# A change to a kernel

A Trainium2 kernel in raw Bass. Each change is traced through the code before it is run; then its result is given, and at the end why.

## The inputs

The reference program's inputs, by name, type and shape:

~~~text
L0_attn_a_x: float32 [2, 2048, 256]
L0_attn_a_w_qkv: float32 [256, 768]
L0_attn_a_w_out: float32 [256, 256]
L0_attn_a_pos_bias: float32 [44, 16]
L0_attn_a_scale_embed: float32 [44, 16]
L0_attn_a_if_gain: float32 [16]
L0_attn_b_Wqkv: float32 [256, 768]
L0_attn_b_Wo: float32 [256, 256]
L0_ffn_W1: float32 [8, 1024, 256]
L0_ffn_b1: float32 [8, 1024]
L0_ffn_W2: float32 [8, 256, 1024]
L0_ffn_b2: float32 [8, 256]
~~~

## The kernel

This version passes the check below. Parts that the changes do not touch are left out, as marked.

~~~python
from contextlib import ExitStack
import numpy as np
import concourse.bass as bass
from concourse import mybir
F32 = mybir.dt.float32
BF16 = mybir.dt.bfloat16
ALU = mybir.AluOpType
ACT = mybir.ActivationFunctionType
AX_X = mybir.AxisListType.X
P = 128
BATCH, T, C = 2, 2048, 256
H, HD = 16, 16
KC = C // P
CH = 512
NCH = T // CH
TILES = CH // P
# ... lines 17 to 19 left out
PAD = 384
GRP, HG = 4, H // 4
SLOT = 32
INTER = 1024
NG = 8
# ... lines 25 to 58 left out
def fold_ffn(nc, W1, W2T, b1, b2, mt_d, bc_d):
    OC = INTER // P
    with ExitStack() as ctx:
        sb = lambda n, s, d: ctx.enter_context(nc.sbuf_tensor(n, s, d))
        sem = lambda n: ctx.enter_context(nc.semaphore(n))
# ... lines 64 to 69 left out
        ps = ctx.enter_context(nc.psum_tensor("fold_ps", [P, 2, 4, CH], F32))
# ... lines 71 to 85 left out
        def _(pe):
            pe.wait_ge(start, 1)
            pe.sem_inc(mm_done, 2)
            with pe.Fori(0, NG // 2) as i:
                for s in range(2):
# ... lines 91 to 96 left out
                    for k in range(OC):
                        last = pe.matmul(ps[0:1, s, 2, 0:C], b1s[:, s, k:k + 1], w2[:, s, k, :],
# ... lines 99 to 101 left out
        def _(dve):
# ... lines 103 to 105 left out
            with dve.Fori(0, NG // 2) as i:
                for s in range(2):
# ... lines 108 to 110 left out
                    dve.tensor_tensor(bc[:, s], ps[0:1, s, 2, 0:C], b2s[:, s], ALU.add).then_inc(evac, 1)
        @block.scalar
        def _(act):
# ... lines 114 to 121 left out
            act.wait_ge(stored, 64 + 32 * NG + 32)
class LayerNorm:
    def __init__(self, sb, sem, PS, ones, spread, eps):
        self.PS, self.ones, self.spread, self.eps = PS, ones, spread, eps
# ... lines 126 to 129 left out
        self.xn = sb("xn", [P, KC, CH], F32)
        (self.mean_ps, self.centered, self.squared, self.var_ps, self.sd_ready, self.rs_ready, self.rs_ps,
         self.xn_ready) = (sem(n) for n in ("mean_ps", "centered", "squared", "var_ps", "sd_ready", "rs_ready",
# ... lines 133 to 135 left out
    def mean(self, pe, banks, x):
        for k in range(KC):
            mm = pe.matmul(self.PS[:, banks[0], :], self.ones[:, :], x[:, k, :], start=(k == 0), stop=(k == KC - 1))
        mm.then_inc(self.mean_ps, 1)
# ... lines 140 to 145 left out
    def var(self, pe, n, banks):
        pe.wait_ge(self.squared, n)
        for k in range(KC):
            for q in range(TILES):
                mm = pe.matmul(self.PS[SLOT * q:SLOT * (q + 1), banks[1], 0:P], self.ones[:, 0:SLOT],
                               self.sq[:, k, q * P:(q + 1) * P], start=(k == 0), stop=(k == KC - 1))
        mm.then_inc(self.var_ps, 1)
    def root(self, act, n, banks):
        act.wait_ge(self.var_ps, n)
        act.activation(self.sd[:, :], self.PS[:, banks[1], 0:P], ACT.Sqrt, bias=self.eps[:, 0:1]).then_inc(self.sd_ready, 1)
# ... lines 156 to 158 left out
    def back(self, pe, n, banks):
        pe.wait_ge(self.rs_ready, n)
        for q in range(TILES):
            mm = pe.matmul(self.PS[:, banks[0], q * P:(q + 1) * P], self.spread[:, q, :], self.rs[:, :],
                           start=True, stop=True)
        mm.then_inc(self.rs_ps, 1)
    def normalise(self, dve, n, banks):
        dve.wait_ge(self.rs_ps, n)
        dve.tensor_tensor(self.xn[:, :, :], self.xm[:, :, :], self.wide(banks[0]), ALU.mult).then_inc(self.xn_ready, 1)
def local_stage(nc, I, D):
    with ExitStack() as ctx:
        sb = lambda n, s, d: ctx.enter_context(nc.sbuf_tensor(n, s, d))
        sem = lambda n: ctx.enter_context(nc.semaphore(n))
        PS = ctx.enter_context(nc.psum_tensor("PSa", [P, 8, CH], F32))
        TP = PS[:, 3, :].bitcast(BF16).rearrange("p (h t) -> p h t", h=8)
        ones = sb("ones", [P, P], F32)
        spread = sb("spread", [P, TILES, P], F32)
# ... lines 176 to 179 left out
        wqkv = sb("wqkv", [P, KC, 3 * C], F32)
        wo = sb("wo", [P, HG, C], F32)
        wqkv_b = sb("wqkv_b", [P, KC, 3 * C], F32)
        wrot = sb("wrot", [P, KC, 2 * C], F32)
        hmask = sb("hmask", [P, 8], F32)
# ... lines 185 to 191 left out
        xh = sb("xh", [P, KC, CH], F32)
        xc = sb("xc", [P, KC, CH], F32)
        cosc = sb("cosc", [P, CH], F32)
        sinc = sb("sinc", [P, CH], F32)
        mtc = sb("mtc", [P, KC, C], F32)
        bcc = sb("bcc", [P, KC], F32)
        qT = sb("qT", [P, KC, CH], F32)
        kT = sb("kT", [P, KC, PAD + T], F32)
# ... lines 200 to 203 left out
        red = sb("red", [P, 4, H], F32)
        attn = sb("attn", [P, H, J], F32)
        rest = sb("rest", [P, H, NEAR], F32)
        parts = sb("parts", [P, H, PARTS, NEAR], BF16)
# ... lines 208 to 217 stand in the diff
        rope_b = sb("rope_b", [P, CH], F32)
# ... lines 219 to 224 stand in the diff
        bias_ready, rope_done = sem("bias_ready"), sem("rope_done")
        x_stored, vb_stored = sem("x_stored"), sem("vb_stored")
        qk_ps, qk_sb, v_ps, v_sb = sem("qk_ps"), sem("qk_sb"), sem("v_ps"), sem("v_sb")
        prod_d_ready, prod_d_used = sem("prod_d_ready"), sem("prod_d_used")
        prod_p_ready, prod_p_used = sem("prod_p_ready"), sem("prod_p_used")
        sc_sb, l_ps, lg_ready = sem("sc_sb"), sem("l_ps"), sem("lg_ready")
        lg_shifted, exp_ready, attn_ready = sem("lg_shifted"), sem("exp_ready"), sem("attn_ready")
        part_cast, rest_ready, parts_ready = sem("part_cast"), sem("rest_ready"), sem("parts_ready")
        tp_ps, tp_sb, sp_ps, a_sb = sem("tp_ps"), sem("tp_sb"), sem("sp_ps"), sem("a_sb")
        far_step, far_ready, pv_ps, o_sb = sem("far_step"), sem("far_ready"), sem("pv_ps"), sem("o_sb")
        y_ps, ffn_ps, x_updated, dve_step = sem("y_ps"), sem("ffn_ps"), sem("x_updated"), sem("dve_step")
        qkb_ps, qkb_read, rope_cast, rope_rest, qparts_ready = (
            sem("qkb_ps"), sem("qkb_read"), sem("rope_cast"), sem("rope_rest"), sem("qparts_ready"))
        qparts_stored = [sem("qparts_stored0"), sem("qparts_stored1")]
        vb_ps, vb_sb = sem("vb_ps"), sem("vb_sb")
        ln = LayerNorm(sb, sem, PS, ones, spread, eps)
        xn, xn_ready = ln.xn, ln.xn_ready
        HEAD_BANKS, TAIL_BANKS = (0, 1), (4, 5)
        head_ln = lambda h: h * 3 + 1
# ... lines 244 to 262 stand in the diff
                const(pbias[:, c], I["pos_bias"][:, 8 * c:8 * c + 8].partition_broadcast(P))
            sp.wait_ge(filled, 1)
            for h in range(8):
                const(se_t[HD * h:HD * (h + 1), :], I["se_t"])
            for j in range(GRP):
                for g in range(HG):
                    const(wo[SLOT * j:SLOT * j + HD, g, :],
                          I["wo"][HD * (GRP * g + j):HD * (GRP * g + j + 1), :])
            sp.wait_ge(filled, 2)
# ... lines 272 to 278 stand in the diff
                sp.dma_start(xc[:, :, :], I["xT"][:, cols].rearrange("(k p) t -> p k t", p=P)).then_inc(tail_ld, 16)
                sp.dma_start(cosc[:, :], I["cosT"][:, cols]).then_inc(tail_ld, 16)
                sp.dma_start(sinc[:, :], I["sinT"][:, cols]).then_inc(tail_ld, 16)
                sp.dma_start(mtc[:, :, :], D["mt_d"][s].rearrange("(k p) n -> p k n", p=P)).then_inc(tail_ld, 16)
                sp.dma_start(bcc[:, :], D["bc_d"][s].rearrange("(k p) -> p k", p=P),
                             allow_slow_non_contiguous=True).then_inc(tail_ld, 16)
            def tail_stores(s):
                cols = bass.ds(s * CH, CH)
                sp.wait_ge(x_updated, s * 2 + 2)
                sp.dma_start(D["x_d"][:, cols].rearrange("(k p) t -> p k t", p=P), xc[:, :, :]).then_inc(x_stored, 16)
                sp.wait_ge(vb_sb, s * 2 + 2)
                sp.dma_start(D["vb_d"][cols, :].rearrange("(k p) n -> p k n", p=P),
                             vb[:, :, :, :].rearrange("p k h d -> p k (h d)")).then_inc(vb_stored, 16)
            with sp.Fori(0, BATCH) as b:
                with sp.Fori(0, NCH) as n:
# ... lines 294 to 296 left out
                    sp.dma_start(D["v_d"][b, bass.ds(n * CH + PAD, CH), :].rearrange("(k p) n -> p k n", p=P),
                                 vnew[:, :, :, :].rearrange("p k h d -> p k (h d)")).then_inc(v_stored, 16)
                    sp.wait_ge(v_stored, it * 16 + 16)
                    sp.dma_start(v7[:, :, :, :].rearrange("p k h d -> p k (h d)"),
                                 D["v_d"][b, bass.ds(n * CH, CH + PAD), :].rearrange("(k p) n -> p k n", p=P)).then_inc(v_ld, 16)
                    sp.dma_start(v96[:, :, :, :].rearrange("p k h d -> p k (h d)"),
                                 D["v_d"][b, bass.ds(n * CH + PAD - 96, CH), :].rearrange("(k p) n -> p k n", p=P)).then_inc(v_ld, 16)
                    sp.wait_ge(ln.centered, head_ln(it))
                    sp.dma_start(xh[:, :, :], I["xT"][:, bass.ds(it * CH + 2 * CH, CH)]
                                 .rearrange("(k p) t -> p k t", p=P)).then_inc(head_ld, 16)
                    tail_stores(it)
            tail_loads(NG)
            tail_stores(NG)
            sp.wait_ge(pad_stored, 16 * BATCH)
            sp.wait_ge(x_stored, 16 * (NG + 1))
            for u in range(2):
                sp.wait_ge(qparts_stored[u], 32 * (NG + 1))
            sp.wait_ge(vb_stored, 16 * (NG + 1))
        @block.gpsimd
        def _(pool):
            pool.memset(wo[:, :, :], 0.0)
            pool.memset(ones[:, :], 1.0 / C).then_inc(filled, 1)
# ... lines 319 to 325 stand in the diff
            pool.wait_ge(filled, 4)
            pool.memset(vb[:, :, :, HD:HD + 1], 1.0).then_inc(filled, 1)
            pool.wait_ge(const_ld, 16 * N_CONST)
            pool.tensor_scalar(se_w[:, :], se_t[:, :], HD ** -0.5, HD ** -0.5, ALU.mult, ALU.add).then_inc(made, 1)
            pool.wait_ge(made, 1)
            for r in range(4):
                view = sj[:, :, :].rearrange("p (a r) (s h) -> p a r s h", r=4, s=4)[:, :, r, r, :]
                w = se_w[:, :].rearrange("p (a r) -> p a r", r=4)[:, :, r]
                pool.tensor_tensor(view, w.unsqueeze(2).broadcast_to([P, J // 4, 8]),
                                   hmask[:, :].unsqueeze(1).broadcast_to([P, J // 4, 8]), ALU.mult).then_inc(made, 1)
            def bias_of(t, tile):
                pool.wait_ge(lg_ready, t * 2)
                for c in range(KC):
                    mask = vmask[:, bass.ds(tile, 1), :].rearrange("p a j -> p (a j)").unsqueeze(2).broadcast_to([P, J, 8])
                    pool.tensor_tensor(bias[:, c], pbias[:, c], mask, ALU.add).then_inc(bias_ready, 1)
            with pool.Fori(0, BATCH) as b:
                with pool.Fori(0, NCH) as n:
# ... lines 343 to 346 left out
                    for m, (c, bank, r, g) in enumerate(PRODUCTS):
                        if ON_POOL[m]:
                            if k >= RING:
                                pool.wait_ge(prod_p_used, it * N_POOL + (k - RING + 1))
                            off = OFFSETS[BANK_J * bank + 4 * g + r]
                            pool.tensor_tensor(prod_p[:, k % RING, :], qT[:, c, :],
                                               kT[:, c, bass.ds(n * CH + (PAD - off), CH)], ALU.mult).then_inc(prod_p_ready, 1)
                            k += 1
                    pool.wait_ge(v_ld, it * 32 + 32)
                    for u in range(TILES):
                        t = it * TILES + u
                        if u < TILES - 1:
                            bias_of(t + 1, n * TILES + (u + 1))
                        pool.wait_ge(attn_ready, t + 1)
                        if u >= 2:
# ... lines 362 to 380 stand in the diff
                if u >= 2:
                    pe.wait_ge(qk_sb, h * 4 + (u - 1))
                for k in range(KC):
                    mm = pe.matmul(PS[:, u % 2, :], wqkv[:, k, u * P:(u + 1) * P], xn[:, k, :],
                                   start=(k == 0), stop=(k == KC - 1))
                mm.then_inc(qk_ps, 1)
            def head_v(h, s):
                if s % 2 == 0:
                    pe.wait_ge(qk_sb, h * 4 + (3 + s // 2))
                for k in range(KC):
                    mm = pe.matmul(PS[:, s // 2, (s % 2) * C:(s % 2 + 1) * C], xn[:, k, s * P:(s + 1) * P],
                                   wqkv[:, k, 2 * C:3 * C], start=(k == 0), stop=(k == KC - 1))
                mm.then_inc(v_ps, 1)
            def tail(s, step, i):
                if step == "y":
                    if i == 0:
                        pe.wait_ge(o_sb, s * TILES)
                    m, g = i // HG, i % HG
                    mm = pe.matmul(PS[:, 2 + m, :], wo[:, g, m * P:(m + 1) * P], oT[:, g, :],
                                   start=(g == 0), stop=(g == HG - 1))
                    if g == HG - 1:
                        mm.then_inc(y_ps, 1)
                elif step == "mean":
                    pe.wait_ge(x_updated, s * 2 + (1 + i))
                    ln.mean(pe, TAIL_BANKS, xc)
                elif step == "var":
                    ln.var(pe, tail_ln(s, i), TAIL_BANKS)
                elif step == "back":
                    ln.back(pe, tail_ln(s, i), TAIL_BANKS)
                elif step == "ffn":
# ... lines 411 to 417 stand in the diff
                elif step == "qk":
                    u, half, k = i // 4, i // 2 % 2, i % 2
                    if i == 0:
# ... lines 421 to 433 stand in the diff
                if c == 0 and u == 0:
                    pe.wait_ge(sc_sb, it * 6 + 6)
                    pe.wait_ge(qkb_read, it * 4 + 3)
                else:
                    pe.wait_ge(lg_ready, (it * TILES + u) * 2 + c)
                for bank, nj in enumerate(BANKS):
                    mrows = 8 * nj
                    tr = pe.transpose(PS[:, 2, bank * P:bank * P + mrows],
                                      sc[0:mrows, 3 * c + bank, u * P:(u + 1) * P], ident[0:mrows, 0:mrows])
                tr.then_inc(l_ps, 1)
            def weights_to_offsets(t, half):
                if half == 0:
                    pe.wait_ge(parts_ready, t + 1)
                pe.wait_ge(tp_sb, t * 2 + half)
                for h in range(8):
                    tr = pe.transpose(TP[0:PARTS * NEAR, h, :],
                                      parts[:, 8 * half + h].rearrange("p s j -> p (s j)"), identb[:, :])
                tr.then_inc(tp_ps, 1)
            def head(h):
                ln.mean(pe, HEAD_BANKS, xh)
                ln.var(pe, head_ln(h), HEAD_BANKS)
                ln.back(pe, head_ln(h), HEAD_BANKS)
                for u in range(4):
                    head_qk(h, u)
                for s in range(TILES):
# ... lines 459 to 464 stand in the diff
                    kd = kp = 0
                    for m, (c, bank, r, g) in enumerate(PRODUCTS):
                        unit = c * len(BANKS) + bank
# ... lines 468 to 489 left out
                    for u in range(TILES):
                        t = it * TILES + u
                        for half in range(2):
                            weights_to_offsets(t, half)
                            if u < TILES - 1:
                                scores_to_tokens(it, u + 1, half)
                        if u == TILES - 1:
                            ln.back(pe, head_ln(it + 1), HEAD_BANKS)
                        pe.wait_ge(tp_sb, t * 2 + 2)
                        for q in range(6):
# ... lines 500 to 508 stand in the diff
                                mm = pe.matmul(PS[:, 4 + q % 3, (tt - first) * H:(tt - first + 1) * H],
                                               band[:, a:a + P], parts_t[:, :, tt], start=True, stop=True)
                            mm.then_inc(sp_ps, 1)
                        if u == 0:
                            pe.wait_ge(head_ld, it * 16 + 32)
                            ln.mean(pe, HEAD_BANKS, xh)
# ... lines 515 to 521 left out
                            pe.wait_ge(v_ld, it * 32 + 32)
                        pe.wait_ge(far_ready, t + 1)
                        pe.wait_ge(o_sb, t)
                        for g in range(HG):
# ... lines 526 to 532 stand in the diff
                                        pe.matmul(out[:, 0:NEAR - 1], v7[:, u + 2, h, :], a1[:, h, :], start=False, stop=False)
                                    else:
                                        mm = pe.matmul(out, far[:, u % 2, h, :], ident[:, :], start=False, stop=True)
                        mm.then_inc(pv_ps, 1)
# ... lines 537 to 541 left out
            for m in range(END + 1):
                for step, i in steps_at(PE_TAIL, m):
                    tail(NG, step, i)
        @block.scalar
        def _(act):
            act.wait_ge(filled, 5)
            QKD = [D["q_d"], D["k_d"]]
            def head_out(h, col, u):
                act.wait_ge(qk_ps, h * 4 + (u + 1))
                dst = qT[:, u, :] if u < 2 else kT[:, u - 2, bass.ds(col, CH)]
# ... lines 552 to 558 stand in the diff
                act.wait_ge(prod_p_used, it * N_POOL + SUMMED[unit][1])
                rows = 8 * BANKS[unit % 3]
                act.copy(sc[0:rows, unit, :], PS[0:rows, unit % 2, :]).then_inc(sc_sb, 1)
            def tail(s, step, i):
# ... lines 563 to 566 left out
                elif step == "cast":
                    act.wait_ge(rope_rest, s * 8 + 2 * i + 1)
                    act.copy(qparts[:, i % 2, 0, :], rope_q[:, :]).then_inc(rope_cast, 1)
                    act.wait_ge(rope_rest, s * 8 + 2 * i + 2)
                    act.copy(qparts[:, i % 2, 1, :], rope_a[:, :]).then_inc(rope_cast, 1)
                elif step == "store":
# ... lines 573 to 584 stand in the diff
                for c in range(KC):
                    e = act.activation(attn[:, 8 * c:8 * c + 8, :], lg[:, c].rearrange("p j h -> p h j"), ACT.Exp)
                e.then_inc(exp_ready, 1)
            def casts(t):
                act.wait_ge(attn_ready, t + 1)
                act.wait_ge(tp_ps, t * 2)
                act.copy(parts[:, :, 0, :], attn[:, :, 0:NEAR]).then_inc(part_cast, 1)
                act.wait_ge(rest_ready, t + 1)
                act.copy(parts[:, :, 1, :], rest[:, :, :]).then_inc(part_cast, 1)
            def band_out(t, q):
                act.wait_ge(sp_ps, t * 6 + (q + 1))
                nt = 32 if q < 5 else NEAR - 1 - 32
                dst = a0[:, :, 32 * q:32 * q + 32] if q < 4 else a1[:, :, 32 * (q - 4):32 * (q - 4) + nt]
                act.copy(dst, PS[:, 4 + q % 3, 0:nt * H].rearrange("p (t h) -> p h t", h=H)).then_inc(a_sb, 1)
            ln.square(act, 1)
            ln.root(act, 1, HEAD_BANKS)
            for u in range(4):
                head_out(0, PAD, u)
            act.wait_ge(pad_stored, 16 * BATCH)
            for s in range(2):
                head_v_out(0, s)
            with act.Fori(0, BATCH) as b:
                with act.Fori(0, NCH) as n:
                    it = b * NCH + n
                    next_col = act.snap(((n + 1) & (NCH - 1)) * CH + PAD)
                    for m in range(END):
                        for step, i in steps_at(ACT_TAIL, m):
                            if step == "scores":
                                scores_out(it, i)
# ... lines 614 to 623 stand in the diff
                        for q in range(6):
                            band_out(t, q)
                            if q == 1 and u < TILES - 1:
                                exponentials(t + 1)
# ... lines 628 to 638 left out
                        act.copy(oT[:, :, u * P:(u + 1) * P],
                                 PS[:, 7, :].rearrange("p (g t) -> p g t", g=HG)).then_inc(o_sb, 1)
                    head_out(it + 1, next_col, 2)
                    head_out(it + 1, next_col, 3)
                    act.wait_ge(v_stored, it * 16 + 16)
                    for s in range(2):
                        head_v_out(it + 1, s)
            for m in range(END):
# ... lines 647 to 660 stand in the diff
                ln.normalise(dve, head_ln(h), HEAD_BANKS)
            def tail(s, step, i):
                if step == "add":
                    dve.wait_ge(tail_ld, s * TAIL_LOADS + TAIL_LOADS)
                    dve.wait_ge(y_ps, s * 2 + 2)
                    dve.tensor_tensor(xc[:, :, :], xc[:, :, :], PS[:, 2:2 + KC, :], ALU.add).then_inc(x_updated, 1)
                elif step == "center":
                    ln.center(dve, tail_ln(s, i), TAIL_BANKS, xc)
                elif step == "inverse":
                    ln.inverse(dve, tail_ln(s, i))
                elif step == "normalise":
                    if i == 0:
                        dve.wait_ge(v_ps, s * 4 + 4)
                    ln.normalise(dve, tail_ln(s, i), TAIL_BANKS)
# ... lines 675 to 685 stand in the diff
                    dve.tensor_tensor(rope_b[:, :], PS[:, bank + 1, :], sinc[:, :], ALU.mult).then_inc(qkb_read, 1)
                    dve.wait_ge(qkb_read, s * 4 + (i + 1))
                    dve.tensor_tensor(rope_q[:, :], rope_a[:, :], rope_b[:, :], ALU.add).then_inc(rope_done, 1)
                    dve.wait_ge(rope_done, s * 4 + (i + 1))
# ... lines 690 to 695 left out
            def add_bias(t, c):
                dve.wait_ge(l_ps, t * 2 + (c + 1))
                dve.wait_ge(bias_ready, t * 2 + (c + 1))
                dve.tensor_tensor(lg[:, c].rearrange("p j h -> p (j h)"), PS[:, 2, 0:8 * J],
                                  bias[:, c].rearrange("p j h -> p (j h)"), ALU.add).then_inc(lg_ready, 1)
            def softmax(t, then):
# ... lines 702 to 710 left out
                then(dve.tensor_reduce(red[:, 1, :], attn[:, :, :], AX_X, ALU.add))
                then(dve.reciprocal(red[:, 2, :], red[:, 1, :]))
                then(dve.tensor_tensor(red[:, 3, :], red[:, 2, :], gain[:, :], ALU.mult))
                i = dve.tensor_tensor(attn[:, :, :], attn[:, :, :], red[:, 3, :].unsqueeze(2).broadcast_to([P, H, J]), ALU.mult)
                i.then_inc(attn_ready, 1)
                dve.wait_ge(part_cast, t * 2 + 1)
                i = dve.tensor_tensor(rest[:, :, :], attn[:, :, 0:NEAR], parts[:, :, 0, :], ALU.subtract)
                i.then_inc(rest_ready, 1)
                dve.wait_ge(part_cast, t * 2 + 2)
# ... lines 720 to 729 stand in the diff
                    count = [0]
                    def then(ins):
                        count[0] += 1
# ... lines 733 to 736 left out
                    for m, (c, bank, r, g) in enumerate(PRODUCTS):
                        if not ON_POOL[m]:
                            if k >= RING:
                                dve.wait_ge(prod_d_used, it * N_DVE + (k - RING + 1))
                            off = OFFSETS[BANK_J * bank + 4 * g + r]
                            dve.tensor_tensor(prod_d[:, k % RING, :], qT[:, c, :],
                                              kT[:, c, bass.ds(n * CH + (PAD - off), CH)], ALU.mult).then_inc(prod_d_ready, 1)
# ... lines 744 to 750 left out
                    for u in range(TILES):
                        t = it * TILES + u
                        for half in range(2):
                            dve.wait_ge(tp_ps, t * 2 + (half + 1))
                            dve.wait_ge(sp_ps, t * 6)
                            dve.tensor_copy(parts_t[:, 8 * half:8 * half + 8, :], TP[0:PARTS * NEAR]).then_inc(tp_sb, 1)
# ... lines 757 to 770 left out
def full_attention(nc, D):
# ... lines 772 to 792 left out
    with ExitStack() as ctx:
        sb = lambda n, s, d: ctx.enter_context(nc.sbuf_tensor(n, s, d))
        sem = lambda n: ctx.enter_context(nc.semaphore(n))
        ps_s = ctx.enter_context(nc.psum_tensor("ps_s", [P, 2, 2, CH], F32))
        ps_m = ctx.enter_context(nc.psum_tensor("ps_m", [P, 3, CH], F32))
        ps_o = ctx.enter_context(nc.psum_tensor("ps_o", [P, CH], F32))
# ... lines 799 to 809 left out
        spread = sb("spread2", [P, TILES, P], F32)
        ou = sb("ou", [P, CH], F32)
        orc = sb("orc", [P, P], F32)
        on = sb("on", [P, CH], F32)
        k0_ld, q0_ld = sem("c_k0_ld"), sem("c_q0_ld")
        (const_ld, filled, qk_ld, qk_ready, va_ld, vb_ld, vc_ld, s_ps, p_ready, pv_done, m_ps, m_read, nm_step,
         nmp_ready, nmt_sb, neg_ld, o_ps, o_sb, orc_ready, on_ready, o_stored) = (sem("c_" + n) for n in (
# ... lines 817 to 826 left out
        def first_k(eng, stack):
            for i in stack:
                eng.dma_start(ks[HD * i:HD * (i + 1), 0, :, :],
                              D["k_d"][K_STACK[i], 0:GRP * HD, CH:CH + T].rearrange("(j d) t -> d j t", d=HD)).then_inc(k0_ld, 16)
        def first_q(eng, chunks, loaded):
            for n in chunks:
                for i in range(6):
                    eng.dma_start(qs[HD * i:HD * (i + 1), n, :, :],
                                  D["q_d"][Q_STACK[i], 0:GRP * HD, (1 + n) * CH:(2 + n) * CH]
                                  .rearrange("(j d) t -> d j t", d=HD)).then_inc(loaded, 16)
# ... lines 837 to 904 left out
        def _(pe):
# ... lines 906 to 924 left out
            def sums(x, pos, part, n=None):
                if part == 0:
                    pe.wait_ge(o_sb, (x if n is None else n) + 1)
                    for q in range(TILES):
                        mm = pe.matmul(ps_m[SLOT * q:SLOT * (q + 1), pos % 3, 0:P], sel[:, :], ou[:, q * P:(q + 1) * P],
                                       start=True, stop=True)
                else:
                    pe.wait_ge(orc_ready, (x if n is None else n) + 1)
                    for q in range(TILES):
                        mm = pe.matmul(ps_m[:, pos % 3, q * P:(q + 1) * P], spread[:, q, :], orc[:, :],
# ... lines 935 to 940 left out
            def weigh(kt, ready):
                pe.wait_ge(p_ready, ready)
                for j in range(GRP):
                    mm = pe.matmul(ps_o[SLOT * j:SLOT * (j + 1), :], vg[:, kt, j, :], pr[:, kt % 2, j, :],
# ... lines 945 to 956 left out
            def iteration(x, steps, plan, q, slot, group, sets, groups):
                pos = 0
                pe.wait_ge(neg_ld, x * 16)
                for kk in range(KT):
# ... lines 961 to 965 left out
                    for pair in range(2):
                        pe.wait_ge(p_ready, x * (2 * KT) + (2 * kk + pair + 1 - 2 * KT))
                        for jj in range(2):
                            j = 2 * pair + jj
                            mm = pe.matmul(ps_s[:, pair, jj, :],
# ... lines 971 to 1097 left out
def final_stage(nc, I, D, out):
    with ExitStack() as ctx:
        sb = lambda n, s, d: ctx.enter_context(nc.sbuf_tensor(n, s, d))
        sem = lambda n: ctx.enter_context(nc.semaphore("f_" + n))
        PS = ctx.enter_context(nc.psum_tensor("PSf", [P, 8, CH], F32))
        ones = sb("f_ones", [P, P], F32)
        spread = sb("f_spread", [P, TILES, P], F32)
        eps = sb("f_eps", [P, 1], F32)
        wo = sb("f_wo", [P, HG, C], F32)
        xc = sb("f_xc", [P, 2, KC, CH], F32)
        oT = sb("f_oT", [P, 2, HG, CH], F32)
        mtc = sb("f_mtc", [P, 2, KC, C], F32)
        bcc = sb("f_bcc", [P, 2, KC], F32)
        filled, const_ld, y_ps, x_added, ffn_ps, x_updated = (
# ... lines 1112 to 1118 left out
        def _(sp):
            sp.wait_ge(filled, 2)
            for j in range(GRP):
                for g in range(HG):
                    sp.dma_start(wo[SLOT * j:SLOT * j + HD, g, :],
                                 I["wo_b"][HD * (GRP * g + j):HD * (GRP * g + j + 1), :]).then_inc(const_ld, 16)
            with sp.Fori(0, BATCH) as b:
                with sp.Fori(0, NCH // 2) as half:
                    for s in range(2):
                        i = b * (NCH // 2) + half
                        sp.wait_ge(y_ps, i * 4 + (2 * s + 2))
                        for g in range(HG):
                            sp.dma_start(oT[:, s, g, :], D["o_d"][b * (HG * NCH) + half * 2 + (2 + g * NCH + s)]).then_inc(o_ld[s], 16)
# ... lines 1132 to 1134 left out
        def _(pool):
            pool.memset(wo[:, :, :], 0.0).then_inc(filled, 1)
            pool.memset(eps[:, :], EPS).then_inc(filled, 1)
            pool.memset(ones[:, :], 1.0 / C).then_inc(filled, 1)
            with pool.Fori(0, PAIRS) as i:
                for s in range(2):
# ... lines 1141 to 1144 left out
                    pool.dma_start(mtc[:, s], D["mt_d"][it + 1].rearrange("(k p) n -> p k n", p=P)).then_inc(rest_ld[s], 16)
# ... lines 1146 to 1148 left out
        def _(pe):
            pe.sem_inc(y_ps, 4)
            def project(i, s, m):
                if m == 0:
                    pe.wait_ge(o_ld[s], i * (16 * HG) + 16 * HG)
                for g in range(HG):
                    mm = pe.matmul(PS[:, 2 * s + m, :], wo[:, g, m * P:(m + 1) * P], oT[:, s, g, :],
                                   start=(g == 0), stop=(g == HG - 1))
                mm.then_inc(y_ps, 1)
            def pair(i, last):
                for s in range(2):
# ... lines 1160 to 1171 left out
                    for m in range(KC):
                        for k in range(KC):
                            mm = pe.matmul(PS[:, 6 + m, :], mtc[:, s, k, m * P:(m + 1) * P], ln.xn[:, k, :],
                                           start=(k == 0), stop=(k == KC - 1))
                        mm.then_inc(ffn_ps, 1)
            pe.wait_ge(filled, 3)
            pe.wait_ge(const_ld, 16 * (GRP * HG + 1))
# ... lines 1179 to 1184 left out
        def _(act):
            act.dma_start(spread[:, :, :], I["spread"]).then_inc(const_ld, 16)
            act.wait_ge(filled, 3)
            with act.Fori(0, PAIRS) as i:
                for s in range(2):
# ... lines 1190 to 1193 left out
                    act.dma_start(out[:, bass.ds(i * (2 * CH) + s * CH, CH)].rearrange("(k p) t -> p k t", p=P),
                                  xc[:, s]).then_inc(stored[s], 16)
        @block.vector
        def _(dve):
            def add(i, s):
                dve.wait_ge(rest_ld[s], i * 48 + 48)
                dve.wait_ge(y_ps, i * 4 + (2 * s + 6))
                dve.tensor_tensor(xc[:, s], xc[:, s], PS[:, 2 * s:2 * s + KC, :], ALU.add).then_inc(x_added, 1)
            def pair(i, last):
                for s in range(2):
                    n = i * 2 + (s + 1)
                    ln.center(dve, n, BANKS_LN, xc[:, s])
                    ln.inverse(dve, n)
                    ln.normalise(dve, n, BANKS_LN)
                    if not (last and s == 1):
                        add(i if s == 0 else i + 1, 1 - s)
                    dve.wait_ge(ffn_ps, i * 4 + (2 * s + 2))
                    for m in range(KC):
                        last_op = dve.scalar_tensor_tensor(out=xc[:, s, m, :], in0=PS[:, 6 + m, :], scalar=bcc[:, s, m:m + 1],
                                                           in1=xc[:, s, m, :], op0=ALU.add, op1=ALU.add)
                    last_op.then_inc(x_updated, 1)
            add(0, 0)
            with dve.Fori(0, PAIRS - 1) as i:
                pair(i, False)
            pair(PAIRS - 1, True)
def build(nc, I, out):
    dram = lambda n, s, d: nc.dram_tensor(n, s, d, kind="Internal").ap()
# ... lines 1221 to 1227 stand in the diff
        "k_d": dram("k_d", (PARTS, C, CH + BATCH * T), BF16),
        "o_d": dram("o_d", (2 + BATCH * HG * NCH, P, CH), F32),
        "identb": I["identb"],
        "one_rows": I["one_rows"],
        "sel": I["sel"],
        "spread": I["spread"],
    }
    fold_ffn(nc, I["W1"], I["W2T"], I["b1"], I["b2"], D["mt_d"], D["bc_d"])
    local_stage(nc, I, D)
    full_attention(nc, D)
    final_stage(nc, I, D, out)
def constants():
    bf = mybir.dt.np(BF16)
    f = np.float32
    inv = (f(1.0) / f(10000.0) ** (np.arange(0, HD, 2, dtype=f) / f(HD))).astype(f)
    ang = np.outer(np.arange(T, dtype=f), inv).astype(f)
# ... lines 1244 to 1262 left out
def kernel(**inputs):
# ... lines 1264 to 1267 left out
    wqkv_b = a["attn_b_Wqkv"]
# ... lines 1269 to 1279 left out
    I = {n: nc.dram_tensor("in_" + n, v.shape, mybir.dt.from_np(v.dtype), kind="ExternalInput").ap()
# ... lines 1281 to 1285 left out
~~~

## The check

Each version is built for the chip and then run in the instruction-level simulator with its race detector on. The run must end, and the outputs must be finite and agree with the reference within bounds. A version can fail by a data race, a semaphore race, a deadlock, NaN or inf, wrong values, a read of memory that it has not written, or a refusal by the build. The simulator fills memory that was never written with NaN and refuses most reads of bytes that still belong to an earlier tile.

## Change 1, to the kernel above

~~~diff
--- before.py
+++ after.py
@@ -208,10 +208,10 @@
         parts_t = sb("parts_t", [PARTS * NEAR, H, P], BF16)
         a0 = sb("a0", [P, H, P], F32)
         a1 = sb("a1", [P, H, NEAR - 1], F32)
-        vnew = sb("vnew", [P, TILES, H, SLOT], F32)
-        v7 = sb("v7", [P, TILES + 3, H, SLOT], F32)
-        v96 = sb("v96", [P, TILES, H, SLOT], F32)
-        far = sb("far", [P, 2, H, SLOT], F32)
+        vnew = sb("vnew", [P, TILES, H, HD], F32)
+        v7 = sb("v7", [P, TILES + 3, H, HD], F32)
+        v96 = sb("v96", [P, TILES, H, HD], F32)
+        far = sb("far", [P, 2, H, HD], F32)
         fart = sb("fart", [P, H, HD], F32)
         oT = sb("oT", [P, HG, CH], F32)
         rope_a = sb("rope_a", [P, CH], F32)
@@ -219,6 +219,7 @@
         rope_q = sb("rope_q", [P, CH], F32)
         qparts = sb("qparts", [P, 2, PARTS, CH], BF16)
         vb = sb("vb", [P, TILES, H, SLOT], F32)
+        first_ld = sem("first_ld")
         const_ld, filled, made = sem("const_ld"), sem("filled"), sem("made")
         pad_stored = sem("pad_stored")
         head_ld, tail_ld, v_stored, v_ld = sem("head_ld"), sem("tail_ld"), sem("v_stored"), sem("v_ld")
@@ -244,19 +245,20 @@
         tail_ln = lambda s, l: s * 3 + (l + 2)
         block = ctx.enter_context(nc.Block())
         TAIL_LOADS = 16 * 5
-        N_CONST = 12 + 8 + GRP * HG
+        N_CONST = 10 + 8 + GRP * HG
         @block.sync
         def _(sp):
             def const(dst, src):
                 sp.dma_start(dst, src).then_inc(const_ld, 16)
+            sp.dma_start(xh[:, :, :], I["xT"][:, CH:2 * CH].rearrange("(k p) t -> p k t", p=P)).then_inc(head_ld, 16)
+            sp.dma_start(spread[:, :, :], I["spread"]).then_inc(first_ld, 16)
+            sp.dma_start(wqkv[:, :, :], I["wqkv"].rearrange("(k p) n -> p k n", p=P)).then_inc(first_ld, 16)
+            const(hmask[:, :], I["hmask"])
             const(ident[:, :], I["ident"])
-            const(spread[:, :, :], I["spread"])
             const(identb[:, :], I["identb"])
             const(band[:, :], I["band"])
-            const(wqkv[:, :, :], I["wqkv"].rearrange("(k p) n -> p k n", p=P))
             const(wqkv_b[:, :, :], I["wqkv_b"].rearrange("(k p) n -> p k n", p=P))
             const(wrot[:, :, :], I["wrot"].rearrange("(k p) n -> p k n", p=P))
-            const(hmask[:, :], I["hmask"])
             const(vmask[:, :, :], I["vmask"])
             const(gain[:, :], I["gain"].partition_broadcast(P))
             for c in range(KC):
@@ -272,7 +274,6 @@
             for b in range(BATCH):
                 sp.dma_start(D["v_d"][b, 0:PAD, :].rearrange("(k p) n -> p k n", p=P),
                              vnew[:, 0:3].rearrange("p k h d -> p k (h d)")).then_inc(pad_stored, 16)
-            sp.dma_start(xh[:, :, :], I["xT"][:, CH:2 * CH].rearrange("(k p) t -> p k t", p=P)).then_inc(head_ld, 16)
             def tail_loads(s):
                 cols = bass.ds(s * CH, CH)
                 sp.wait_ge(x_stored, s * 16)
@@ -319,7 +320,6 @@
             pool.memset(vnew[:, :, :, :], 0.0).then_inc(filled, 1)
             pool.memset(kT[:, :, 0:PAD], 0.0)
             pool.memset(eps[:, :], EPS)
-            pool.memset(far[:, :, :, :], 0.0)
             pool.memset(oT[:, :, :], 0.0)
             pool.memset(sj[:, :, :], 0.0).then_inc(filled, 1)
             pool.memset(vb[:, :, :, :], 0.0).then_inc(filled, 1)
@@ -362,19 +362,18 @@
                             pool.wait_ge(pv_ps, t - 1)
                         for f, src in enumerate((v7[:, u + 2], v96[:, u], v7[:, u])):
                             w = attn[:, :, NEAR + f:NEAR + f + 1].broadcast_to([P, H, HD])
-                            dst = far[:, u % 2, :, 0:HD] if f == 0 else fart[:, :, :]
-                            pool.tensor_tensor(dst, w, src[:, :, 0:HD], ALU.mult).then_inc(far_step, 1)
+                            dst = far[:, u % 2, :, :] if f == 0 else fart[:, :, :]
+                            pool.tensor_tensor(dst, w, src[:, :, :], ALU.mult).then_inc(far_step, 1)
                             if f:
                                 pool.wait_ge(far_step, t * 5 + 2 * f)
-                                i = pool.tensor_tensor(far[:, u % 2, :, 0:HD], far[:, u % 2, :, 0:HD], fart[:, :, :], ALU.add)
+                                i = pool.tensor_tensor(far[:, u % 2, :, :], far[:, u % 2, :, :], fart[:, :, :], ALU.add)
                                 i.then_inc(far_step, 1)
                                 pool.wait_ge(far_step, t * 5 + 2 * f + 1)
                         pool.sem_inc(far_ready, 1)
         @block.tensor
         def _(pe):
             pe.wait_ge(filled, 5)
-            pe.wait_ge(const_ld, 16 * N_CONST)
-            pe.wait_ge(made, 5)
+            pe.wait_ge(first_ld, 32)
             def head_qk(h, u):
                 if u == 0:
                     pe.wait_ge(xn_ready, head_ln(h))
@@ -411,7 +410,7 @@
                     if i == 0:
                         pe.wait_ge(xn_ready, tail_ln(s, 0))
                     m, k = i // KC, i % KC
-                    mm = pe.matmul(PS[:, 6 + m, :], mtc[:, k, m * P:(m + 1) * P], xn[:, k, :],
+                    mm = pe.matmul(PS[:, 2 + m, :], mtc[:, k, m * P:(m + 1) * P], xn[:, k, :],
                                    start=(k == 0), stop=(k == KC - 1))
                     if k == KC - 1:
                         mm.then_inc(ffn_ps, 1)
@@ -421,13 +420,15 @@
                         pe.wait_ge(xn_ready, tail_ln(s, 1))
                     if u >= 2 and i % 4 == 0:
                         pe.wait_ge(qkb_read, s * 4 + (u - 1))
-                    mm = pe.matmul(PS[:, (2, 6)[u % 2] + half, :], (wqkv_b, wrot)[half][:, k, u * P:(u + 1) * P], xn[:, k, :],
+                    mm = pe.matmul(PS[:, (2, 4)[u % 2] + half, :], (wqkv_b, wrot)[half][:, k, u * P:(u + 1) * P], xn[:, k, :],
                                    start=(k == 0), stop=(k == KC - 1))
                     if i % 4 == 3:
                         mm.then_inc(qkb_ps, 1)
                 else:
+                    if i == 2:
+                        pe.wait_ge(vb_sb, s * 2 + 1)
                     for k in range(KC):
-                        mm = pe.matmul(PS[:, 4 + i // 2, (i % 2) * C:(i % 2 + 1) * C], xn[:, k, i * P:(i + 1) * P],
+                        mm = pe.matmul(PS[:, 6, (i % 2) * C:(i % 2 + 1) * C], xn[:, k, i * P:(i + 1) * P],
                                        wqkv_b[:, k, 2 * C:3 * C], start=(k == 0), stop=(k == KC - 1))
                     mm.then_inc(vb_ps, 1)
             def scores_to_tokens(it, u, c):
@@ -459,6 +460,8 @@
                     head_v(h, s)
             pe.wait_ge(head_ld, 16)
             head(0)
+            pe.wait_ge(const_ld, 16 * N_CONST)
+            pe.wait_ge(made, 5)
             with pe.Fori(0, BATCH) as b:
                 with pe.Fori(0, NCH) as n:
                     it = b * NCH + n
@@ -500,9 +503,9 @@
                             if q >= 3:
                                 pe.wait_ge(a_sb, t * 6 + (q - 2))
                             elif u == 0 and q < 2:
-                                pe.wait_ge(vb_sb, it * 2 + (q + 1))
+                                pe.wait_ge(qkb_read, it * 4 + 4)
                             elif u == 0:
-                                pe.wait_ge(qkb_read, it * 4 + 4)
+                                pe.wait_ge(vb_sb, it * 2 + 2)
                             first = 32 * q if q < 4 else 32 * (q - 4)
                             for tt in range(first, min(first + 32, P if q < 4 else NEAR - 1)):
                                 a = (2 * P - 1 - tt) if q < 4 else (P - 1 - tt)
@@ -526,7 +529,7 @@
                             for step in range(3):
                                 for jh in range(GRP):
                                     h = GRP * g + jh
-                                    out = PS[SLOT * jh:SLOT * (jh + 1), 7, g * P:(g + 1) * P]
+                                    out = PS[SLOT * jh:SLOT * jh + HD, 7, g * P:(g + 1) * P]
                                     if step == 0:
                                         pe.matmul(out, v7[:, u + 3, h, :], a0[:, h, :], start=True, stop=False)
                                     elif step == 1:
@@ -552,7 +555,7 @@
                 act.copy(dst, PS[:, u % 2, :]).then_inc(qk_sb, 1)
             def head_v_out(h, s):
                 act.wait_ge(v_ps, h * 4 + (2 * s + 2))
-                act.copy(vnew[:, 2 * s:2 * s + 2, :, 0:HD],
+                act.copy(vnew[:, 2 * s:2 * s + 2, :, :],
                          PS[:, s, :].rearrange("p (s h d) -> p s h d", s=2, d=HD)).then_inc(v_sb, 1)
             def scores_out(it, unit):
                 act.wait_ge(prod_d_used, it * N_DVE + SUMMED[unit][0])
@@ -573,12 +576,11 @@
                     act.wait_ge(qparts_ready, s * 4 + i + 1)
                     dst = QKD[i // 2][:, (i % 2) * P:(i % 2 + 1) * P, bass.ds(s * CH, CH)]
                     act.dma_start(dst.rearrange("s p t -> p s t"), qparts[:, i % 2, :, :]).then_inc(qparts_stored[i % 2], 16)
-            def values_out(s):
+            def values_out(s, i):
                 act.wait_ge(vb_stored, s * 16)
-                for i in range(2):
-                    act.wait_ge(vb_ps, s * 4 + (2 * i + 2))
-                    act.copy(vb[:, 2 * i:2 * i + 2, :, 0:HD],
-                             PS[:, 4 + i, :].rearrange("p (s h d) -> p s h d", s=2, d=HD)).then_inc(vb_sb, 1)
+                act.wait_ge(vb_ps, s * 4 + (2 * i + 2))
+                act.copy(vb[:, 2 * i:2 * i + 2, :, 0:HD],
+                         PS[:, 6, :].rearrange("p (s h d) -> p s h d", s=2, d=HD)).then_inc(vb_sb, 1)
             def exponentials(t):
                 act.wait_ge(lg_shifted, t + 1)
                 act.wait_ge(far_ready, t)
@@ -614,10 +616,11 @@
                             else:
                                 tail(it, step, i)
                     exponentials(it * TILES)
+                    values_out(it, 0)
                     casts(it * TILES)
                     tail(it, "store", 2)
                     tail(it, "cast", 3)
-                    values_out(it)
+                    values_out(it, 1)
                     tail(it, "store", 3)
                     for u in range(TILES):
                         t = it * TILES + u
@@ -647,14 +650,14 @@
                 for step, i in steps_at(ACT_TAIL, m):
                     tail(NG, step, i)
             tail(NG, "store", 2)
+            values_out(NG, 0)
             tail(NG, "cast", 3)
-            values_out(NG)
+            values_out(NG, 1)
             tail(NG, "store", 3)
         STEPS = TILES * 4
         @block.vector
         def _(dve):
             dve.wait_ge(filled, 5)
-            dve.wait_ge(const_ld, 16 * N_CONST)
             def normalise_head(h):
                 if not (isinstance(h, int) and h == 0):
                     dve.wait_ge(vb_ps, h * 4)
@@ -675,11 +678,11 @@
                 elif step == "update":
                     dve.wait_ge(ffn_ps, s * 2 + 2)
                     for m in range(KC):
-                        last = dve.scalar_tensor_tensor(out=xc[:, m, :], in0=PS[:, 6 + m, :], scalar=bcc[:, m:m + 1],
+                        last = dve.scalar_tensor_tensor(out=xc[:, m, :], in0=PS[:, 2 + m, :], scalar=bcc[:, m:m + 1],
                                                         in1=xc[:, m, :], op0=ALU.add, op1=ALU.add)
                     last.then_inc(x_updated, 1)
                 else:
-                    bank = (2, 6)[i % 2]
+                    bank = (2, 4)[i % 2]
                     dve.wait_ge(qkb_ps, s * 4 + (i + 1))
                     dve.wait_ge(qparts_ready, s * 4 + i)
                     dve.tensor_tensor(rope_a[:, :], PS[:, bank, :], cosc[:, :], ALU.mult)
@@ -720,10 +723,12 @@
                 i = dve.tensor_tensor(parts[:, :, 2, :], rest[:, :, :], parts[:, :, 1, :], ALU.subtract)
                 i.then_inc(parts_ready, 1)
                 dve.wait_ge(parts_ready, t + 1)
+            dve.memset(PS[:, 7, :], 0.0)
             dve.wait_ge(head_ld, 16)
             ln.center(dve, 1, HEAD_BANKS, xh)
             ln.inverse(dve, 1)
             normalise_head(0)
+            dve.wait_ge(const_ld, 16 * N_CONST)
             with dve.Fori(0, BATCH) as b:
                 with dve.Fori(0, NCH) as n:
                     it = b * NCH + n
@@ -1221,7 +1226,7 @@
     D = {
         "mt_d": dram("mt_d", (1 + NG, C, C), F32),
         "bc_d": dram("bc_d", (1 + NG, C), F32),
-        "v_d": dram("v_d", (BATCH, PAD + T, H * SLOT), F32),
+        "v_d": dram("v_d", (BATCH, PAD + T, C), F32),
         "vb_d": dram("vb_d", (CH + BATCH * T, H * SLOT), F32),
         "x_d": dram("x_d", (C, CH + BATCH * T), F32),
         "q_d": dram("q_d", (PARTS, C, CH + BATCH * T), BF16),
~~~

### Trace

1. Hunks in order:
 - `vnew`, `v7`, `v96`, `far` go from `SLOT`=32 to `HD`=16 in the last dim.
 - A new semaphore `first_ld` appears, and `N_CONST` goes from 12+8+16 to 10+8+16.
 - The `xh`, `spread` and `wqkv` loads come first; `hmask` moves up.
 - The `far` memset goes; the pool's far products lose their `0:HD` slices.
 - PE waits for `first_ld` 32 first, and for `const_ld` and `made` after `head(0)`.
 - ffn moves from banks 6,7 to 2,3; qk from (2,3),(6,7) to (2,3),(4,5); vb from 4,5 to 6 alone, with a wait on `vb_sb`.
 - The waits at band q=0..2 are swapped; pv writes 16 rows per slot.
 - `values_out` is split in two on ACT.
 - DVE zeroes bank 7, and its `const_ld` wait moves after the first normalise.
 - `v_d` becomes `C`=256 wide.

2. Shapes. `vnew[...]` flattened is 16·16 = 256 per row, and `v_d` rows are now `C` = 256. The v7 load takes `CH + PAD` = 896 = 7·128 rows, which fits `TILES + 3` = 7. `head_v_out` writes `vnew[:, 2*s:2*s + 2, :, :]` from 2·16·16 = 512 columns. As pv weights, `v7[:, u + 3, h, :]` has 16 columns, and `out` is `SLOT*jh:SLOT*jh + HD`, 16 rows starting at 0, 32, 64 or 96. The shapes agree.

3. Is `far` read unwritten without its memset? The f=0 product writes all of `far[:, u % 2, :, :]`, and f=1,2 add to it before `far_ready`. Every byte read is written.

4. Does ACT read rows 16..31 of each bank-7 slot without a writer? `act.copy(oT[:, :, ...], PS[:, 7, :]...)` reads all 128 partitions, while pv now writes half. `dve.memset(PS[:, 7, :], 0.0)` gives the others zero, in fp32, which VectorE may write to PSUM. Does anyone overwrite those rows later? ffn and qk have left bank 7, and no other printed access names it. On the Trainium skill's PSUM page a matmul leaves data untouched on the inactive partitions of a quadrant; only bits change, and pv never names those rows. So oT's pad rows stay 0, against wo's zeroed pad rows.

5. Is the memset ordered with pv and the ACT read? It carries no increment. It precedes DVE's normalise, whose `xn_ready` PE takes in `head(0)`; the later pv then feeds ACT through `pv_ps`. VectorE is strict FIFO, and a held next instruction aside, the kernel itself counts on later completion covering earlier: `rope_a` has no increment, and its reader waits only for the following op's `qkb_read`. By pv of tile 0 PE has also taken `lg_ready` and `tp_sb`, many DVE operations later. Ordered.

6. Start-up loads. `first_ld`: two DMAs of 16, one wait for 32, the full total. `head(0)` reads `xh` (`head_ld` 16), `ones` (`filled` 5), `spread` and `wqkv` (`first_ld`). `ident`, `band`, `sj`, `wo` and `wqkv_b` are used after the moved waits. DVE's first centre call shows xh, and normalise shows xm, xn and PSUM; the bodies of `center` and `inverse` are left out. Consts counted: hmask, ident, identb, band, wqkv_b, wrot, vmask, gain = 8, plus pbias 2, plus 8 + 16 = 34 = `N_CONST`.

7. Banks 2,3. y writes them and DVE's add reads them, giving `x_updated` s·2+1; mean, then `xn_ready` tail_ln(s,0), follow before ffn writes. DVE's update reads them, giving s·2+2; `xn_ready` tail_ln(s,1) precedes qk u=0. qk u=2 waits `qkb_read` s·4+1. `scores_to_tokens` into bank 2 waits it·4+3, the read of u=2. Closed.

8. Banks 4,5. LN's last read is the normalise behind `xn_ready` tail_ln(s,1), and root's read of bank 5 is earlier in that chain. qk u=1 then writes 4,5; u=3 waits s·4+2. Band q=0,1 at u=0 now wait `qkb_read` it·4+4, the read of u=3. Closed at it=0 (value 4) and at it=7 (value 32).

9. Bank 6. Its previous users are bands q=2 and q=5 of the last tile. ACT's `band_out` precedes `o_sb`, and y's `o_sb, s * TILES` wait is earlier on PE. vb i=0,1 fill it; i=2 waits `vb_sb` s·2+1, the first copy; band q=2 waits it·2+2, the second. For s=NG: 17, then 18, matching the increments. Closed.

10. Does the new `vb_sb` wait make a cycle? ACT reaches `values_out(it, 0)` only after `exponentials(it * TILES)`, which waits `lg_shifted`, hence both `l_ps` of tile 0 from PE. If PE issued vb i=2 before `scores_to_tokens(it, 0, ·)`, PE would wait for ACT, ACT for DVE and DVE for PE. If it comes after, ACT passes, copies, and PE continues. The PE order is in left-out lines 468 to 489 and in the hidden `PE_TAIL`, so no cycle is shown. PE's epilogue runs to `END + 1` against ACT's `END`, which fits a last slot for vb but does not prove it.

11. The rest of that chain. `values_out(it, 0)` needs `vb_ps` it·4+2 and `vb_stored` it·16, the latter from SP's `tail_stores(it-1)`, which needs only `vb_sb` it·2. Casts come after, so PE's wait at i=2 needs none of `parts_ready`. Band q=0's earlier wait for `qkb_read` +4 adds nothing: formerly its `vb_sb` came after ACT's `cast` 3, which itself needs `rope_rest` of rope 3. In the epilogue `store` 2 precedes `values_out(NG, 0)` and needs only `qparts_ready` of i=2. No cycle in the printed part.

12. `normalise_head` waits `vb_ps` h·4, four increments per iteration still, so xn is not overwritten early. SBUF use falls, so space is no concern.

13. Forecast: buffers, banks and counts close. The riskiest new access is ACT's read of the half-unwritten bank 7, closed by `dve.memset(PS[:, 7, :], 0.0)`. What remains is a deadlock if the hidden PE order puts vb i=2 before tile 0's transposes, which no printed line shows. A pass is expected.

Verdict before the run: it passes the check (chance of passing: 77 in 100).

### Result

The version passed the check.

## Why change 1 passed

A near version was refused by the build:

~~~text
ValueError: I-420 (InstMemset): outs[0], tensor 'PSa', is in PSUM, which the Pool engine (nc.gpsimd) cannot read or write, and the compiler refuses it. Issue this instruction on nc.vector or nc.scalar, or give it a tensor in SBUF
  line 1288, in kernel: build(nc, I, out)
  line 1241, in build: local_stage(nc, I, D)
  line 316, in local_stage: @block.gpsimd
  line 323, in _: pool.memset(PS[:, 7, :], 0.0)
~~~

From that version to this one:

~~~diff
--- before.py
+++ after.py
@@ -321,5 +321,4 @@
             pool.memset(kT[:, :, 0:PAD], 0.0)
             pool.memset(eps[:, :], EPS)
-            pool.memset(PS[:, 7, :], 0.0)
             pool.memset(oT[:, :, :], 0.0)
             pool.memset(sj[:, :, :], 0.0).then_inc(filled, 1)
@@ -725,4 +724,5 @@
                 i.then_inc(parts_ready, 1)
                 dve.wait_ge(parts_ready, t + 1)
+            dve.memset(PS[:, 7, :], 0.0)
             dve.wait_ge(head_ld, 16)
             ln.center(dve, 1, HEAD_BANKS, xh)
~~~

The narrow `v7` and `far` make pv write only `PS[SLOT * jh:SLOT * jh + HD, 7, ...]`, 16 of every 32 rows of bank 7. ACT still copies `PS[:, 7, :]` whole into `oT`, and y multiplies all of `oT` by `wo`. Rows 16 to 31 of each slot therefore need a writer. Zero rows in `wo` would not cancel NaN from memory never written. The line that supplies them is `dve.memset(PS[:, 7, :], 0.0)`. With ffn, qk and vb moved to banks 2 to 6, no printed later line names those rows, so one zeroing at the start lasts.

The near version differs in that one line: `pool.memset(PS[:, 7, :], 0.0)`. The build refused it, since instruction I-420 (InstMemset) puts `PSa`, a PSUM tensor, on Pool. The message states the rule, and the Trainium skill's PSUM page agrees that GpSimd cannot touch PSUM. VectorE may write PSUM in a 4-byte dtype, and `PS` is F32.

That run shows only the wrong engine being refused. What happens with no memset at all is not run. The other risk, banks reused early, is held by `pe.wait_ge(vb_sb, s * 2 + 1)` and the swapped band waits.

On a chip. No chip run of this version is shown, and a pass in the simulator leaves that open.

The trace in hindsight. The forecast was right. Step 4 decided it: it found the half-written bank 7 and the DVE memset that fills it, and named VectorE as a legal writer. Recounted: 34 constants, 896 rows in seven blocks of 128, `vb_sb` at 17 and 18 for the last tail, all correct.

Step 8 says "Closed at it=0 (value 4) and at it=7 (value 32)"; both agree with it·4+4.

Step 11 is wrong in one clause: it says `tail_stores(it-1)` "needs only `vb_sb` it·2", but `sp.wait_ge(x_updated, s * 2 + 2)` stands before that store, so SP first needs `x_updated` it·2, which the previous tail gives, as well as its own earlier waits. Step 10 rested on the left-out PE order and `PE_TAIL`; the run ended, so that open deadlock does not occur. Step 6 left the bodies of `center` and `inverse` unseen; the pass settles that they read no late constant harmfully in the simulator.

To carry over. When a matmul output is narrowed but a later copy still reads every partition of the bank, find who writes the remaining rows, and check that this writer's engine can reach PSUM: VectorE can, GpSimd cannot.
